# A change to a kernel

A Trainium2 kernel in raw Bass. Each change is traced through the code before it is run; then its result is given, and at the end why.

## The inputs

The reference program's inputs, by name, type and shape:

~~~text
x: float32 [32, 112, 512]
ctx_512: float32 [32, 375, 128]
L0_xattn_Wq: float32 [512, 512]
L0_xattn_Wkv_expand: float32 [1024, 128]
L0_xattn_Wout: float32 [512, 512]
L0_ffn_gate_w: float32 [8, 512]
L0_ffn_expert_fc1: float32 [8, 352, 512]
L0_ffn_expert_fc2: float32 [8, 352, 512]
L0_ffn_expert_proj: float32 [8, 512, 352]
L0_ffn_shared_fc1: float32 [1408, 512]
L0_ffn_shared_fc2: float32 [1408, 512]
L0_ffn_shared_proj: float32 [512, 1408]
L0_ffn_shared_gate_w: float32 [1, 512]
~~~

## The kernel

This version passes the check below. Parts that the changes do not touch are left out, as marked.

~~~python
from contextlib import ExitStack
import numpy as np
import concourse.bass as bass
from concourse import mybir
F32 = mybir.dt.float32
F32R = mybir.dt.float32r
I32 = mybir.dt.int32
ALU = mybir.AluOpType
ACT = mybir.ActivationFunctionType
AX = mybir.AxisListType
P = 128
SEQ = 112
C = 512
KC = C // P
HEADS = 16
HD = C // HEADS
LAT = 128
EXPERTS = 8
TB = 4
PEELED = 3
GT = TB * SEQ
JOB = 512
JT = JOB // P
FE = 352
F_CHUNKS = [(0, 128), (128, 128), (256, 96)]
FS = 1408
SC = FS // P
# ... lines 28 to 30 left out
def at_least(eng, sem, count):
    if isinstance(count, int) and count <= 0:
        return
    eng.wait_ge(sem, count)
# ... lines 35 to 44 left out
class Turns:
# ... lines 46 to 55 left out
    def nth(self, g, j, stage, part=0):
        if stage not in ("xT", "q", "k") and j < 0:
            g, j = g - 1, j + TB
        b = self.bank(stage, part)
        if isinstance(g, int):
            return sum(len(self.of(i, b)) for i in range(g)) + self.of(g, b).index((j, stage, part)) + 1
        all_of = [key for key, _, bank in TURNS if bank == b]
        return sum(len(self.of(i, b)) for i in range(PEELED)) + (g - PEELED) * len(all_of) + all_of.index((j, stage, part)) + 1
    def bank(self, stage, part=0):
        return next(bank for key, _, bank in TURNS if key[1:] == (stage, part))
def build_program(nc, x, ctxT, wq, wkv, wout, gates, w_experts, w_shared, out):
    NB = x.shape[0]
    NG = NB // TB
    NTOK = NB * SEQ
    NJOBS = (2 * NTOK + EXPERTS * (JOB - 1)) // JOB
    LIST = -(-NTOK // JOB) * JOB
    CHUNKS = LIST // JOB
    SLOTS = (EXPERTS - 1) * LIST + (NJOBS - EXPERTS + 1) * JOB
    SLOTS = max(SLOTS, EXPERTS * LIST)
    assert NB % TB == 0 and NG >= 6 and SLOTS % P == 0
    WJ = 2 * KC * FE + 3 * C
    WS = (2 * KC + 4) * P
    ctx = ExitStack()
    with ctx:
# ... lines 80 to 83 left out
        x1_dram = nc.dram_tensor("x1_dram", [NTOK, C], F32).ap()
        normed_dram = nc.dram_tensor("normed_dram", [NTOK, C], F32).ap()
        normedT_dram = nc.dram_tensor("normedT_dram", [NG, P, KC * GT], F32).ap()
        lists_dram = nc.dram_tensor("lists_dram", [SLOTS, 1], I32).ap()
        expert_out_dram = nc.dram_tensor("expert_out_dram", [NJOBS * JOB, C], F32).ap()
        route_dram = nc.dram_tensor("route_dram", [NG, SEQ, 7 * TB], F32).ap()
        psum = ctx.enter_context(nc.psum_tensor("psum", [P, 8, 512], F32))
        def bank(b, rows=P, cols=512):
            return psum[0:rows, b, 0:cols]
        ident = keep("ident", [P, P])
        jobs_i = keep("jobs_i", [1, 2 * NJOBS], I32)
        prefer = keep("prefer", [SEQ, TB, EXPERTS])
        moved = keep("moved", [SEQ, TB, EXPERTS])
        wj_raw = keep("wj_raw", [P, WJ])
# ... lines 98 to 100 left out
        wq_hi, wq_lo = sa("wq_hi", [P, KC, C], F32R), sa("wq_lo", [P, KC, C], F32R)
        wkv_hi, wkv_lo = sa("wkv_hi", [P, 2 * C], F32R), sa("wkv_lo", [P, 2 * C], F32R)
        wout_hi, wout_lo = sa("wout_hi", [P, KC, C], F32R), sa("wout_lo", [P, KC, C], F32R)
# ... lines 104 to 113 left out
        x_in = sa("x_in", [SEQ, TB, C])
        x_res = sa("x_res", [SEQ, 2, C])
        xn1 = sa("xn1", [SEQ, TB, C])
# ... lines 117 to 119 left out
        xT_hi, xT_lo = sa("xT_hi", [P, KC, GT], F32R), sa("xT_lo", [P, KC, GT], F32R)
        ctx_in = sa("ctx_in", [LAT, GT])
        ctx_hi, ctx_lo = sa("ctx_hi", [LAT, GT], F32R), sa("ctx_lo", [LAT, GT], F32R)
        qT, kT = sa("qT", [P, KC, GT]), sa("kT", [P, KC, GT])
        v_sb = sa("v_sb", [SEQ, 2, C])
# ... lines 125 to 134 left out
        x1 = sa("x1", [SEQ, 2, C])
        xn2 = sa("xn2", [SEQ, 2, C])
        xn2T = sa("xn2T", [P, 2, KC, SEQ])
        logits = sa("logits", [SEQ, TB, EXPERTS + 1])
        rt = {n: sa("rt_" + n, [SEQ, TB, EXPERTS]) for n in
              ("z", "e", "p", "eq", "w", "one1", "one2", "rest", "rank", "pick")}
        rt1 = {n: sa("rt1_" + n, [SEQ, TB]) for n in ("m", "s", "r", "w", "g", "ge", "g2")}
        route = sa("route", [SEQ, 7, TB])
        slots_i = sa("slots_i", [SEQ, 2, TB], I32)
        chosen = sa("chosen", [SEQ, TB + 1, EXPERTS])
        jb = {n: sa("jb_" + n, [SEQ, EXPERTS]) for n in ("total", "n", "end", "begin", "rows")}
        job_no = sa("job_no", [1, NJOBS, EXPERTS])
        job_w = sa("job_w", [1, NJOBS, EXPERTS])
        job_f = sa("job_f", [1, 4, NJOBS])
        wkv_raw = sa("wkv_raw", [P, 2 * C])
        phase_a.close()
# ... lines 151 to 182 stand in the diff
            "ctx_loaded ctx_hi_made ctx_split "
            "stats1 rstd1_made xn1_ready stats2 rstd2_made xn2_ready "
            "smax_made max_made scores_done exp_done xT_hi_made attnT_hi_made attnT_split rinv_made rinv_spread "
            "router_z router_exp choice_step choice_ready slot_step slots_ready lists_stored ids_moved stat1_raw stat2_raw z_step "
            "route_stored table_step table_ready pow_step "
            "waits_over phase_a_done").split()
        S = {n: sem(n) for n in names}
        w_loaded = [sem(f"w_loaded{n}") for n in range(3)]
        x_loaded = [sem(f"x_loaded{j}") for j in range(TB)]
        xres_loaded = [sem(f"xres_loaded{i}") for i in range(2)]
        x1_stored = [sem(f"x1_stored{i}") for i in range(2)]
        xn2_stored = [sem(f"xn2_stored{i}") for i in range(2)]
        xn2T_stored = [sem(f"xn2T_stored{i}") for i in range(2)]
# ... lines 196 to 200 left out
        CN = ("wc_hi_made wc_split hc_hi_made hc_split gT_hi_made "
              "proj_c_done y_filled y_emptied y_stored phase_c_done").split()
# ... lines 203 to 205 left out
        BN = ("ws_hi_made ws_split nT_loaded nT_hi_made nT_split hs_hi_made "
              "hs_split proj_s_done shared_filled shared_added base_loaded route_b_loaded slot_b_step slot_b_made "
              "routed_added out_stored").split()
        S.update({n: sem(n) for n in BN})
        ws_loaded = [sem(f"ws_loaded{i}") for i in range(2)]
        routed_loaded = [sem(f"routed_loaded{i}") for i in range(2)]
        filled_b = {b: sem(f"filled_b{b}") for b in range(4, 8)}
# ... lines 213 to 225 left out
        def jobs(eng, body):
            pairs = (NJOBS - 2 - 3) // 2
            for n in range(3):
                body(n, n % 2)
            with eng.Fori(0, pairs) as i:
                body(2 * i + 3, 1)
                body(2 * i + 4, 0)
            for n in range(3 + 2 * pairs, NJOBS):
                body(n, n % 2)
        def last_job(n):
            return isinstance(n, int) and n == NJOBS - 1
        def is_job(n):
            return not isinstance(n, int) or n < NJOBS
# ... lines 239 to 241 left out
        def nth_b(g, i):
            return g * (6 if i % 2 == 0 else 5) + i // 2 + 1
        def wait_h_c(eng, n, i):
            eng.wait_ge(emptied_c[JOB_TURNS["h2"][i]], nth_c(n, "h2", i))
        def wait_h_s(eng, g, i):
            eng.wait_ge(emptied_b[5 + 2 * (i % 2)], nth_b(g, i))
# ... lines 248 to 256 left out
        WEIGHTS = [(wkv, wkv_raw[:, :], wkv_hi[:, :], wkv_lo[:, :])]
        for n, (w, hi, lo) in enumerate(((wq, wq_hi, wq_lo), (wout, wout_hi, wout_lo))):
            WEIGHTS.append((w, wj_raw[:, n * KC * C:(n + 1) * KC * C],
                            hi[:, :, :].rearrange("p k n -> p (k n)"), lo[:, :, :].rearrange("p k n -> p (k n)")))
        def wait_filled(eng, g, j, stage, part=0):
            eng.wait_ge(filled[turns.bank(stage, part)], nth(g, j, stage, part))
        def wait_emptied(eng, g, j, stage, part=0):
            eng.wait_ge(emptied[turns.bank(stage, part)], nth(g, j, stage, part))
# ... lines 265 to 273 left out
        def settled(eng):
            eng.sem_inc(S["waits_over"], 1)
        def is_first(g):
            return isinstance(g, int) and g == 0
# ... lines 278 to 283 left out
        def _(sp):
# ... lines 285 to 296 left out
            sp.dma_start(wj_raw[:, :], w_experts[0]).then_inc(wjraw_loaded[0], 16)
            def body(g):
                if before(g, NG - 1):
                    sp.wait_ge(S["ctx_split"], g + 1)
                    sp.dma_start(ctx_in[:, :], ctxT[bass.ds(g + 1, 1)].rearrange("a p n -> (a p) n")).then_inc(S["ctx_loaded"], 16)
                for j in range(TB):
                    t = g * TB + j
                    if there(g, j, 2):
                        wait_emptied(sp, g, j, "proj")
                        sp.dma_start(x1_rows[bass.ds(t - 2, 1)].rearrange("a s c -> (a s) c"),
                                     x1[:, j % 2, :]).then_inc(x1_stored[j % 2], 16)
                    if there(g, j, 0):
                        sp.dma_start(x_res[:, j % 2, :],
                                     x[bass.ds(t, 1)].rearrange("a s c -> (a s) c")).then_inc(xres_loaded[j % 2], 16)
                    if there(g, j, 3):
                        sp.wait_ge(S["xn2_ready"], t - 2)
                        sp.dma_start(normed_rows[bass.ds(t - 3, 1)].rearrange("a s c -> (a s) c"),
# ... lines 314 to 316 left out
                        sp.dma_start(normedT_dram[bass.ds(g3, 1)].rearrange("a p (k b s) -> (a p) k b s", k=KC, b=TB)[:, :, j3, :],
                                     xn2T[:, (j + 1) % 2, :, :]).then_inc(xn2T_stored[(j + 1) % 2], 16)
                    if before(g, NG - 2):
                        sp.wait_ge(S["xn1_ready"], t + TB + 1)
                        sp.dma_start(x_in[:, j, :],
                                     x[bass.ds(t + 2 * TB, 1)].rearrange("a s c -> (a s) c")).then_inc(x_loaded[j], 16)
                if routes(g):
                    sp.wait_ge(S["slots_ready"], g - 1)
                    sp.dma_start(route_dram[bass.ds(g - 2, 1)].rearrange("a s c -> (a s) c"),
                                 route[:, :, :].rearrange("s f b -> s (f b)")).then_inc(S["route_stored"], 16)
            groups(sp, body, 2)
            for i in range(2):
                sp.wait_ge(x1_stored[i], 16 * NB // 2)
                sp.wait_ge(xn2_stored[i], 16 * NB // 2)
                sp.wait_ge(xn2T_stored[i], 16 * NB // 2)
            sp.wait_ge(S["route_stored"], 16 * NG)
            sp.wait_ge(wjraw_loaded[0], 16)
            sp.wait_ge(S["gates_loaded"], 16)
            sp.sem_inc(S["phase_a_done"], 1)
            lists_of = lists_dram.rearrange("(r p j) a -> r p (j a)", p=P, j=JT)
            rows_of = expert_out_dram.rearrange("(r p j) c -> r p (j c)", p=P, j=JT)
# ... lines 338 to 343 stand in the diff
                settled(sp)
                row = sp.value_load(jobs_i[0:1, bass.ds(n + NJOBS, 1)], min_val=0, max_val=SLOTS // JOB - 1)
                sp.dma_start(job_ids[p][:, :], lists_of[bass.ds(row, 1)].rearrange("a p j -> (a p) j")).then_inc(ids_loaded[p], 16)
            def load_weights(n, p):
                if not (isinstance(n, int) and n < 2):
                    sp.wait_ge(S["wc_split"], 2 * (n - 1))
                settled(sp)
                expert = sp.value_load(jobs_i[0:1, bass.ds(n, 1)], min_val=0, max_val=EXPERTS - 1)
                sp.dma_start(wj_raws[p][:, :], w_experts[bass.ds(expert, 1)].rearrange("a p n -> (a p) n")).then_inc(wjraw_loaded[p], 16)
            load_ids(0, 0)
            load_ids(1, 1)
            load_weights(1, 1)
            def job_body(n, p):
# ... lines 357 to 378 stand in the diff
                    sp.dma_start(out_rows[bass.ds(g - 1, 1)].rearrange("a s b c -> (a s) b c"), base[:, :, :]).then_inc(S["out_stored"], 16)
# ... lines 380 to 390 stand in the diff
            sp.wait_ge(S["shared_added"], TB * NG)
            sp.dma_start(out_rows[NG - 1], base[:, :, :]).then_inc(S["out_stored"], 16)
            sp.wait_ge(S["out_stored"], 16 * NG)
        @block.tensor
        def _(pe):
            def product(out_ap, pairs):
                n, last = 0, 3 * len(pairs) - 1
                for (ah, al), (bh, bl) in pairs:
                    for u, v in ((ah, bh), (ah, bl), (al, bh)):
                        mm = pe.matmul(out_ap, u, v, start=(n == 0), stop=(n == last))
                        n += 1
                return mm
            def take(g, j, stage, part=0):
                count = nth(g, j, stage, part) - 1
                b = turns.bank(stage, part)
                at_least(pe, emptied[b], count)
                return b
            def front(g):
                pe.wait_ge(S["xn1_ready"], (g + 1) * TB)
                for half in ((0, 1), (2, 3)):
# ... lines 411 to 415 left out
                    if is_first(g):
                        pe.wait_ge(S["w_split"], 1)
                    pe.wait_ge(S["ctx_split"], g + 1)
                    for m in half:
                        b, cols = take(g, -1, "k", m), slice(m * P, (m + 1) * P)
                        product(bank(b, P, GT), [((wkv_hi[:, cols], wkv_lo[:, cols]), (ctx_hi[:, :], ctx_lo[:, :]))]).then_inc(filled[b], 1)
                if is_first(g):
# ... lines 423 to 425 left out
                for m in range(KC):
                    b, cols = take(g, -1, "q", m), slice(m * P, (m + 1) * P)
                    product(bank(b, P, GT), [((wq_hi[:, k, cols], wq_lo[:, k, cols]), (xT_hi[:, k, :], xT_lo[:, k, :]))
                                             for k in range(KC)]).then_inc(filled[b], 1)
            def step(g, j):
                t = g * TB + j
                tok = slice(j * SEQ, (j + 1) * SEQ)
                if there(g, j, 0):
                    def masks(i):
                        if not (is_first(g) and j == 0):
# ... lines 436 to 438 left out
                    if is_first(g) and j == 0:
# ... lines 440 to 479 left out
                if there(g, j, 0):
                    b = take(g, j, "value")
                    product(bank(b, SEQ), [((ctx_hi[:, tok], ctx_lo[:, tok]), (wkv_hi[:, C:2 * C], wkv_lo[:, C:2 * C]))]).then_inc(filled[b], 1)
# ... lines 483 to 488 left out
                if there(g, j, 2):
                    if is_first(g):
# ... lines 491 to 495 left out
                if there(g, j, 3):
                    if is_first(g):
# ... lines 498 to 521 left out
            pe.sem_inc(S["phase_a_done"], 1)
            def take_c(n, stage, i):
                b = JOB_TURNS[stage][i]
                at_least(pe, emptied_c[b], nth_c(n, stage, i) - 1)
                return b
            def tokens(n, p, ks):
                for k in ks:
                    if k == 0:
                        pe.wait_ge(gathered[p], times(16 * JT, n, p))
                    b = take_c(n, "xT", k)
                    for j in range(JT):
                        mm = pe.transpose(psum[:, b, j * P:(j + 1) * P], xg[p][:, j, k * P:(k + 1) * P], ident[:, :])
                    mm.then_inc(filled_c[b], 1)
            def hidden(n, p, i):
                at, rows = F_CHUNKS[i]
                for c, stage in enumerate(("h1", "h2")):
                    b = take_c(n, stage, i)
                    pairs = []
                    for k in range(KC):
                        cols = slice(c * KC * FE + k * FE + at, c * KC * FE + k * FE + at + rows)
                        pairs.append(((wj_hi[p][:, cols], wj_lo[p][:, cols]), (gT_hi[:, k, :], gT_lo[:, k, :])))
                    product(bank(b, rows, JOB), pairs).then_inc(filled_c[b], 1)
            def project(n, p, i):
                rows = F_CHUNKS[i][1]
                pe.wait_ge(S["hc_split"], 3 * n + i + 1)
                if i == 0:
                    pe.wait_ge(S["wc_split"], 2 * (n + 1))
                    at_least(pe, S["y_emptied"], JT * n)
                cols = slice(2 * KC * FE + i * C, 2 * KC * FE + (i + 1) * C)
                w_hi, w_lo = wj_hi[p][0:rows, cols], wj_lo[p][0:rows, cols]
                for j in range(JT):
                    tok = slice(j * P, (j + 1) * P)
                    a_hi, a_lo = hc_hi[0:rows, i, tok], hc_lo[0:rows, i, tok]
                    for q, (u, v) in enumerate(((a_hi, w_hi), (a_hi, w_lo), (a_lo, w_hi))):
                        mm = pe.matmul(bank(j), u, v, start=(i == 0 and q == 0), stop=(i == 2 and q == 2))
                mm.then_inc(S["y_filled" if i == 2 else "proj_c_done"], 1)
            def job_body(n, p):
                for k in range(KC):
                    pe.wait_ge(emptied_c[JOB_TURNS["xT"][k]], nth_c(n, "xT", k))
                pe.wait_ge(S["wc_split"], 2 * n + 1)
                hidden(n, p, 0)
                hidden(n, p, 1)
                project(n, p, 0)
                hidden(n, p, 2)
                if not last_job(n):
                    tokens(n + 1, 1 - p, (0, 1))
                project(n, p, 1)
                if not last_job(n):
                    tokens(n + 1, 1 - p, (2, 3))
# ... lines 571 to 577 stand in the diff
                    pe.wait_ge(S["ws_split"], i + 1)
                if i == 0:
                    pe.wait_ge(S["nT_split"], KC * (g + 1))
                for c in range(2):
                    b = 4 + 2 * (i % 2) + c
                    at_least(pe, emptied_b[b], nth_b(g, i) - 1)
# ... lines 584 to 596 stand in the diff
                    for q, (u, v) in enumerate(((a_hi, w_hi), (a_hi, w_lo), (a_lo, w_hi))):
                        mm = pe.matmul(bank(j, SEQ), u, v, start=(i == 0 and q == 0), stop=(i == SC - 1 and q == 2))
                mm.then_inc(S["proj_s_done"], 1)
            def shared_body(g):
                hidden_s(g, 0)
                for i in range(1, SC):
                    hidden_s(g, i)
                    project_s(g, i - 1)
                project_s(g, SC - 1)
            shared_groups(pe, shared_body)
        @block.scalar
        def _(act):
            def weights_hi(n):
                act.wait_ge(w_loaded[n], 16)
                act.activation(WEIGHTS[n][2], WEIGHTS[n][1], ACT.Copy).then_inc(S["w_hi_made"], 1)
            for n in range(3):
                weights_hi(n)
            def body(g):
                if there(g, -1, 0):
                    def evacuate(stage, dst, m):
                        b = turns.bank(stage, m)
                        wait_filled(act, g, -1, stage, m)
                        act.activation(dst[:, m, :], bank(b, P, GT), ACT.Copy).then_inc(emptied[b], 1)
                    if not is_first(g):
                        wait_filled(act, g - 1, -1, "q", 3)
                        act.wait_ge(S["scores_done"], 2 * g * TB)
                    for half in ((0, 1), (2, 3)):
                        for k in half:
                            wait_filled(act, g, -1, "xT", k)
                            act.activation(xT_hi[:, k, :], bank(turns.bank("xT", k), P, GT), ACT.Copy).then_inc(S["xT_hi_made"], 1)
# ... lines 627 to 630 left out
                for j in range(TB):
# ... lines 632 to 636 left out
                    if there(g, j, 1):
# ... lines 638 to 640 left out
                        act.activation(rinv_wide[:, :, :], rinv[:, :].unsqueeze(2).to_broadcast([SEQ, HEADS, HD]), ACT.Copy).then_inc(S["rinv_spread"], 1)
# ... lines 642 to 645 left out
                        act.activation(rinvT[:, :], bank(b, P, GT), ACT.Copy).then_inc(emptied[b], 1)
                        for i in range(4):
                            b = turns.bank("probsT", i)
                            wait_filled(act, g, j, "probsT", i)
                            act.activation(probsT[:, 4 * i:4 * i + 4, :].rearrange("s h q -> s (h q)"), bank(b, SEQ, GT), ACT.Copy).then_inc(emptied[b], 1)
                    if there(g, j, 0):
                        at_least(act, S["rinv_made"], t - 1)
# ... lines 653 to 660 left out
                    if there(g, j, 1):
# ... lines 662 to 664 left out
                        act.activation(aT_hi[:, (j + 1) % 2, :, :].rearrange("p k s -> p (k s)"), attnT[:, :], ACT.Copy).then_inc(S["attnT_hi_made"], 1)
            groups(act, body, 0)
            act.wait_ge(S["exp_done"], 2 * NB)
            act.sem_inc(S["phase_a_done"], 1)
            def tokens_hi(n, ks):
                for k in ks:
                    if k == 0 and not (isinstance(n, int) and n == 0):
                        act.wait_ge(filled_c[5], nth_c(n - 1, "h2", 2))
                    b = JOB_TURNS["xT"][k]
                    act.wait_ge(filled_c[b], nth_c(n, "xT", k))
                    act.activation(gT_hi[:, k, :], bank(b), ACT.Copy).then_inc(S["gT_hi_made"], 1)
            def silu_c_of(n, i):
                rows = F_CHUNKS[i][1]
                b = JOB_TURNS["h1"][i]
                if not (isinstance(n, int) and n == 0):
                    wait_h_c(act, n - 1, i)
                act.wait_ge(filled_c[b], nth_c(n, "h1", i))
                act.activation(silu_c[0:rows, i, :], bank(b, rows), ACT.Silu).then_inc(emptied_c[b], 1)
            def h_hi_of(n, i):
                rows = F_CHUNKS[i][1]
                if not (isinstance(n, int) and n == 0):
# ... lines 686 to 691 stand in the diff
                silu_c_of(n, 1)
                h_hi_of(n, 1)
                silu_c_of(n, 2)
                if not last_job(n):
                    tokens_hi(n + 1, (0, 1))
# ... lines 697 to 702 stand in the diff
                for j in range(2):
                    act.activation(y_c[:, j, :], bank(j), ACT.Copy).then_inc(S["y_emptied"], 1)
            act.wait_ge(S["phase_a_done"], 5)
            act.wait_ge(wjraw_loaded[0], 16)
            for part in W_PARTS:
                act.activation(wj_hi[0][:, part], wj_raw[:, part], ACT.Copy).then_inc(S["wc_hi_made"], 1)
            tokens_hi(0, range(KC))
# ... lines 710 to 725 stand in the diff
                    act.activation(silu_s[:, :], bank(b, P, GT), ACT.Silu).then_inc(emptied_b[b], 1)
# ... lines 727 to 742 stand in the diff
            pool.memset(ident[:, :], 0.0).then_inc(S["pow_step"], 1)
            pool.memset(mask_f[:, :], 0.0).then_inc(S["pow_step"], 1)
            pool.memset(before_f[:, :], 1.0).then_inc(S["pow_step"], 1)
            pool.memset(neg_half[:, :], -0.5).then_inc(S["consts_made"], 1)
            pool.memset(ones_f[:, :], 1.0).then_inc(S["consts_made"], 1)
            pool.memset(zero_ids[:, :], 0).then_inc(S["consts_made"], 1)
            pool.iota(token_id[:, :], pattern=[[SEQ, TB]], base=0, channel_multiplier=1).then_inc(S["consts_made"], 1)
            pool.wait_ge(S["pow_step"], 3)
            pool.affine_select(out=ident[:, :], in_=ident[:, :], compare_op=ALU.not_equal, fill=1.0, base=0,
                               pattern=[[-1, P]], channel_multiplier=1).then_inc(S["consts_made"], 1)
            pool.affine_select(out=mask_f[:, :], in_=mask_f[:, :], compare_op=ALU.is_ge, fill=MASKED, base=0,
                               pattern=[[0, TB], [-1, SEQ]], channel_multiplier=1).then_inc(S["consts_made"], 1)
            pool.affine_select(out=before_f[:, :], in_=before_f[:, :], compare_op=ALU.is_gt, fill=0.0, base=0,
# ... lines 756 to 758 left out
            def inverse_root(mv, rs, slot, stats_sem, made_sem, n):
                at_least(pool, S[made_sem], 2 * n - 2)
# ... lines 761 to 765 left out
            def split_context(g):
                if not is_first(g):
# ... lines 768 to 772 left out
                pool.tensor_tensor(ctx_lo[:, :], ctx_in[:, :], ctx_hi[:, :].bitcast(F32), ALU.subtract).then_inc(S["ctx_split"], 1)
# ... lines 774 to 776 left out
            def body(g):
# ... lines 778 to 785 left out
                if routes(g):
# ... lines 787 to 790 left out
                    for c in range(2):
                        for b in range(TB):
                            pool.indirect_dma_start(out=lists_dram, out_offset=bass.IndirectOffsetOnAxis(ap=slots_i[:, c, b:b + 1], axis=0),
# ... lines 794 to 796 left out
                    pool.tensor_scalar(token_id[:, :], token_id[:, :], float(GT), 1.0, ALU.add, ALU.mult).then_inc(S["ids_moved"], 1)
                    pool.wait_ge(S["ids_moved"], g - 1)
            groups(pool, body, 1)
            pool.sem_inc(S["phase_a_done"], 1)
            pool.wait_ge(S["phase_a_done"], 5)
            def split_hi(n, p):
                pool.wait_ge(wjraw_loaded[p], times(16, n, p))
                if not (isinstance(n, int) and n < 2):
                    pool.wait_ge(S["y_filled"], n - 1)
# ... lines 806 to 808 left out
                for part in W_PARTS:
                    pool.tensor_scalar(wj_hi[p][:, part], wj_raws[p][:, part], 1.0, 0.0, ALU.mult, ALU.add).then_inc(S["wc_hi_made"], 1)
            def gather(n, p):
# ... lines 812 to 815 left out
                pool.wait_ge(ids_loaded[p], times(16, n, p))
                settled(pool)
                for j in range(JT):
                    pool.indirect_dma_start(out=xg[p][:, j, :], out_offset=None, in_=normed_dram,
                                            in_offset=bass.IndirectOffsetOnAxis(ap=job_ids[p][:, j:j + 1], axis=0)).then_inc(gathered[p], 16)
            gather(0, 0)
            gather(1, 1)
            def job_body(n, p):
                if not last_job(n):
                    split_hi(n + 1, 1 - p)
                if is_job(n + 2):
                    gather(n + 2, p)
            jobs(pool, job_body)
# ... lines 829 to 835 stand in the diff
                    pool.wait_ge(S["slot_b_made"], g + 1)
                    settled(pool)
                    for c in range(2):
                        pool.indirect_dma_start(out=routed[:, b % 2, c, :], out_offset=None, in_=expert_out_dram,
                                                in_offset=bass.IndirectOffsetOnAxis(ap=slot_b[:, c, b:b + 1], axis=0)).then_inc(routed_loaded[b % 2], 16)
            shared_groups(pool, shared_body)
        @block.vector
        def _(dve):
            dve.wait_ge(S["consts_made"], 7)
            dve.tensor_copy(ident_r[:, :], ident[0:SEQ, 0:SEQ]).then_inc(S["consts_copied"], 1)
            dve.tensor_copy(mask_r[:, :], mask_f[:, :]).then_inc(S["consts_copied"], 1)
            for e in range(EXPERTS):
                dve.memset(prefer[:, :, e:e + 1], float(EXPERTS - e)).then_inc(S["consts_copied"], 1)
                dve.memset(list_at[:, :, e:e + 1], float(e * LIST)).then_inc(S["consts_copied"], 1)
            dve.memset(chosen[:, :, :], 0.0).then_inc(S["consts_copied"], 1)
            for n in range(NJOBS):
                dve.memset(job_no[:, n, :], float(n)).then_inc(S["consts_copied"], 1)
            CONSTS = 2 + 2 * EXPERTS + 1 + NJOBS
            def stats(src, stat, mv, slot, raw_sem, done_sem, n):
                at_least(dve, S[done_sem], n - 1)
# ... lines 856 to 859 left out
            def normalise(dst, src, mv, rs, slot):
                return dve.tensor_scalar(dst, src, mv[:, slot, 0:1], rs[:, slot, 1:2], ALU.subtract, ALU.mult)
            def stats1(j, n, loads):
                at_least(dve, S["xn1_ready"], n - 2)
# ... lines 864 to 868 left out
            def weights_lo(n):
                _, raw, hi, lo = WEIGHTS[n]
                dve.wait_ge(S["w_hi_made"], n + 1)
                dve.tensor_tensor(lo, raw, hi.bitcast(F32), ALU.subtract).then_inc(S["w_split"], 1)
# ... lines 873 to 883 left out
            def front(g):
                for k in range(KC):
                    b = turns.bank("xT", k)
                    dve.wait_ge(S["xT_hi_made"], g * KC + k + 1)
                    dve.tensor_tensor(xT_lo[:, k, :], bank(b, P, GT), xT_hi[:, k, :].bitcast(F32), ALU.subtract).then_inc(emptied[b], 1)
            def step(g, j):
# ... lines 890 to 906 left out
                if there(g, j, 0):
                    for i in range(2):
                        dve.wait_ge(S["scores_done"], 2 * t + i + 1)
                        scores = psum[0:SEQ, 2 * i:2 * i + 2, 0:GT].rearrange("s r (m k) -> s r m k", m=4)
# ... lines 911 to 913 left out
                if there(g, j, 1):
                    at_least(dve, S["attnT_split"], t - 1)
# ... lines 916 to 918 left out
                    dve.tensor_tensor(attnT[:, :], bank(b, P, GT), rinvT[:, :], ALU.mult).then_inc(emptied[b], 1)
# ... lines 920 to 923 left out
                if there(g, j, 3):
# ... lines 925 to 929 left out
                    dve.tensor_copy(xn2T[:, (j + 1) % 2, :, :].rearrange("p k s -> p (k s)"), bank(b, P, GT)).then_inc(emptied[b], 1)
# ... lines 931 to 936 left out
                if there(g, j, 2):
# ... lines 938 to 940 left out
                    at_least(dve, S["xn2_ready"], t - 3)
# ... lines 942 to 944 left out
                if there(g, j, 3):
                    at_least(dve, S["router_z"], 2 * (g - 1) if j < 3 else 2 * g)
# ... lines 947 to 949 left out
                if j == 2 and routes(g):
                    b = turns.bank("rank")
                    wait_filled(dve, g, j, "rank")
                    at_least(dve, S["slot_step"], (g - 2) * SLOT_STEPS)
# ... lines 954 to 958 left out
                if there(g, j, 1):
                    dve.wait_ge(S["attnT_hi_made"], t)
                    hi = aT_hi[:, (j + 1) % 2, :, :].rearrange("p k s -> p (k s)")
                    dve.tensor_tensor(aT_lo[:, (j + 1) % 2, :, :].rearrange("p k s -> p (k s)"), attnT[:, :],
                                      hi.bitcast(F32), ALU.subtract).then_inc(S["attnT_split"], 1)
# ... lines 964 to 973 left out
            def route_z(g):
# ... lines 975 to 977 left out
                dve.tensor_tensor(rt["z"][:, :, :], logits[:, :, 0:EXPERTS], spread(rt1["m"][:, :]), ALU.subtract).then_inc(S["router_z"], 1)
                dve.tensor_copy(rt1["g"][:, :], logits[:, :, EXPERTS]).then_inc(S["router_z"], 1)
            CHOICE_STEPS = (10, 11)
            def choose(g, half):
# ... lines 982 to 986 left out
                at_least(dve, S["choice_ready"], g - 1)
# ... lines 988 to 1013 left out
            def place(g):
# ... lines 1015 to 1023 left out
                dve.sem_inc(S["slots_ready"], 1)
# ... lines 1025 to 1041 left out
            link(dve.tensor_tensor(jb["begin"][:, :], jb["end"][:, :], jb["n"][:, :], ALU.subtract))
            job_shape = [1, NJOBS, EXPERTS]
# ... lines 1044 to 1049 left out
            link(dve.tensor_tensor(job_f[:, 2, :], job_no[:, :, 0], job_f[:, 1, :], ALU.subtract))
# ... lines 1051 to 1053 left out
            for b in range(TB):
                link(dve.tensor_tensor(moved[:, b, :], jb["rows"][:, :], list_at[:, b, :], ALU.subtract))
            link(dve.tensor_copy(jobs_i[:, 0:NJOBS], job_f[:, 0, :]))
            link(dve.tensor_copy(jobs_i[:, NJOBS:2 * NJOBS], job_f[:, 2, :]))
            dve.sem_inc(S["table_ready"], 1)
            dve.sem_inc(S["phase_a_done"], 1)
            def tokens_lo(n, ks):
                for k in ks:
                    b = JOB_TURNS["xT"][k]
                    dve.wait_ge(S["gT_hi_made"], KC * n + k + 1)
                    dve.tensor_tensor(gT_lo[:, k, :], bank(b), gT_hi[:, k, :].bitcast(F32), ALU.subtract).then_inc(emptied_c[b], 1)
            def h_of(n, i):
                rows = F_CHUNKS[i][1]
                b = JOB_TURNS["h2"][i]
                at_least(dve, S["hc_split"], 3 * (n - 1) + i + 1)
                dve.wait_ge(emptied_c[JOB_TURNS["h1"][i]], nth_c(n, "h1", i))
                dve.wait_ge(filled_c[b], nth_c(n, "h2", i))
                dve.tensor_tensor(h_c[0:rows, i, :], bank(b, rows), silu_c[0:rows, i, :], ALU.mult).then_inc(emptied_c[b], 1)
            def h_lo_of(n, i):
                rows = F_CHUNKS[i][1]
                dve.wait_ge(S["hc_hi_made"], 3 * n + i + 1)
                dve.tensor_tensor(hc_lo[0:rows, i, :], h_c[0:rows, i, :], hc_hi[0:rows, i, :].bitcast(F32), ALU.subtract).then_inc(S["hc_split"], 1)
            def split_lo(n, p, part):
# ... lines 1077 to 1082 stand in the diff
                    h_lo_of(n, i)
                    if not last_job(n):
                        split_lo(n + 1, 1 - p, i)
                h_of(n, 2)
                if not last_job(n):
                    tokens_lo(n + 1, (0, 1))
# ... lines 1089 to 1094 stand in the diff
                for j in range(2, JT):
                    dve.tensor_copy(y_c[:, j, :], bank(j)).then_inc(S["y_emptied"], 1)
            dve.wait_ge(S["phase_a_done"], 5)
            split_lo(0, 0, 0)
            split_lo(0, 0, 1)
            tokens_lo(0, range(KC))
# ... lines 1101 to 1125 stand in the diff
                        link, count = chain("slot_b_step", 8 * g)
                        for c in range(2):
                            link(dve.tensor_tensor(hit[:, :, :], prefer[:, :, :], spread(route_b[:, (5 + c) * TB:(6 + c) * TB]), ALU.is_equal))
                            link(dve.tensor_tensor(hit[:, :, :], hit[:, :, :], moved[:, :, :], ALU.mult))
                            link(dve.tensor_reduce(shift[:, :], hit[:, :, :], AX.X, ALU.add))
                            link(dve.tensor_tensor(place_f[:, c, :], route_b[:, (3 + c) * TB:(4 + c) * TB], shift[:, :], ALU.add))
                        dve.tensor_copy(slot_b[:, :, :], place_f[:, :, :]).then_inc(S["slot_b_made"], 1)
                    if 4 <= i < 4 + TB:
                        b = i - 4
                        dve.wait_ge(S["base_loaded"], 16 * (g + 1))
                        dve.wait_ge(routed_loaded[b % 2], 32 * (2 * g + b // 2 + 1))
                        for c in range(2):
                            dve.scalar_tensor_tensor(base[:, b, :], routed[:, b % 2, c, :], route_b[:, c * TB + b:c * TB + b + 1], base[:, b, :],
                                                     ALU.mult, ALU.add).then_inc(S["routed_added"], 1)
                            dve.wait_ge(S["routed_added"], 2 * (TB * g + b) + c + 1)
                if not (isinstance(g, int) and g == NG - 1):
                    split_nT_lo(g + 1)
                dve.wait_ge(S["proj_s_done"], SC * (g + 1))
# ... lines 1144 to 1152 stand in the diff
    return np.ascontiguousarray(w.reshape(k, w.shape[0] // k, w.shape[1]).transpose(1, 0, 2).reshape(w.shape[0] // k, -1))
def lay_out(x, ctx_512, L0_xattn_Wq, L0_xattn_Wkv_expand, L0_xattn_Wout, L0_ffn_gate_w, L0_ffn_expert_fc1,
            L0_ffn_expert_fc2, L0_ffn_expert_proj, L0_ffn_shared_fc1, L0_ffn_shared_fc2, L0_ffn_shared_proj,
            L0_ffn_shared_gate_w):
    f = [np.asarray(a) for a in (x, ctx_512, L0_xattn_Wq, L0_xattn_Wkv_expand, L0_xattn_Wout, L0_ffn_gate_w,
                                 L0_ffn_expert_fc1, L0_ffn_expert_fc2, L0_ffn_expert_proj, L0_ffn_shared_fc1,
                                 L0_ffn_shared_fc2, L0_ffn_shared_proj, L0_ffn_shared_gate_w)]
    x, ctx, wq, wkv, wout, gate, e1, e2, ep, s1, s2, sp, sg = f
    nb = x.shape[0]
    ctxT = np.ascontiguousarray(ctx[:, :SEQ].reshape(nb // TB, TB * SEQ, LAT).transpose(0, 2, 1))
    gates = chunked(np.concatenate([gate, sg], 0).T, KC)
    w_experts = np.zeros((EXPERTS, P, 2 * KC * FE + 3 * C), x.dtype)
    for e in range(EXPERTS):
        w_experts[e, :, 0:KC * FE] = chunked(e1[e].T, KC)
        w_experts[e, :, KC * FE:2 * KC * FE] = chunked(e2[e].T, KC)
        for i, (at, n) in enumerate(F_CHUNKS):
            w_experts[e, :n, 2 * KC * FE + i * C:2 * KC * FE + (i + 1) * C] = ep[e].T[at:at + n]
    w_shared = np.zeros((SC, P, (2 * KC + 4) * P), x.dtype)
    for i in range(SC):
        rows = slice(i * P, (i + 1) * P)
        w_shared[i, :, 0:KC * P] = chunked(s1[rows].T, KC)
        w_shared[i, :, KC * P:2 * KC * P] = chunked(s2[rows].T, KC)
        w_shared[i, :, 2 * KC * P:] = sp.T[rows]
    return {"x": np.ascontiguousarray(x), "ctxT": ctxT, "wq": chunked(wq.T, KC), "wkv": np.ascontiguousarray(wkv.T),
            "wout": chunked(wout.T, KC), "gates": gates, "w_experts": w_experts, "w_shared": w_shared}
def kernel(**inputs):
# ... lines 1179 to 1183 left out
    for name in _INS:
        arrays["in_" + name] = laid[name]
        args.append(nc.dram_tensor("in_" + name, laid[name].shape, mybir.dt.from_np(laid[name].dtype), kind="ExternalInput").ap())
    args.append(nc.dram_tensor("out_x", laid["x"].shape, F32, kind="ExternalOutput").ap())
# ... lines 1188 to 1190 left out
~~~

## The check

Each version is built for the chip and then run in the instruction-level simulator with its race detector on. The run must end, and the outputs must be finite and agree with the reference within bounds. A version can fail by a data race, a semaphore race, a deadlock, NaN or inf, wrong values, a read of memory that it has not written, or a refusal by the build. The simulator fills memory that was never written with NaN and refuses most reads of bytes that still belong to an earlier tile.

## Change 1, to the kernel above

~~~diff
--- before.py
+++ after.py
@@ -151,32 +151,34 @@
         phase_c = ExitStack()
         def sc(name, shape, dt=F32):
             return phase_c.enter_context(nc.sbuf_tensor(name, shape, dt))
+        y_c = sc("y_c", [P, JT, C])
         wj_raws = [wj_raw, sc("wj_raw1", [P, WJ])]
         wj_hi = [sc(f"wj_hi{i}", [P, WJ], F32R) for i in range(2)]
         wj_lo = [sc(f"wj_lo{i}", [P, WJ], F32R) for i in range(2)]
         job_ids = [sc(f"job_ids{i}", [P, JT], I32) for i in range(2)]
-        xg = [sc(f"xg{i}", [P, JT, C]) for i in range(2)]
         gT_hi, gT_lo = sc("gT_hi", [P, KC, JOB], F32R), sc("gT_lo", [P, KC, JOB], F32R)
         silu_c = sc("silu_c", [P, 3, JOB])
         h_c = sc("h_c", [P, 3, JOB])
         hc_hi, hc_lo = sc("hc_hi", [P, 3, JOB], F32R), sc("hc_lo", [P, 3, JOB], F32R)
-        y_c = sc("y_c", [P, JT, C])
+        xg = [sc(f"xg{i}", [P, JT, C]) for i in range(2)]
         phase_c.close()
         phase_b = ExitStack()
         def sb(name, shape, dt=F32):
             return phase_b.enter_context(nc.sbuf_tensor(name, shape, dt))
-        ws_hi, ws_lo = sb("ws_hi", [P, SC, WS], F32R), sb("ws_lo", [P, SC, WS], F32R)
-        nT_in = sb("nT_in", [P, KC * GT])
-        nT_hi, nT_lo = sb("nT_hi", [P, KC, GT], F32R), sb("nT_lo", [P, KC, GT], F32R)
+        base = sb("base", [SEQ, TB, C])
+        ws_rest = [sb(n, [P, SC - 1, WS], F32R) for n in ("ws_hi", "ws_lo")]
         silu_s = sb("silu_s", [P, GT])
         h_s = sb("h_s", [P, GT])
         hs_hi, hs_lo = sb("hs_hi", [P, 2, GT], F32R), sb("hs_lo", [P, 2, GT], F32R)
-        base = sb("base", [SEQ, TB, C])
         routed = sb("routed", [SEQ, 2, 2, C])
         route_b = sb("route_b", [SEQ, 7 * TB])
         hit, shift = sb("hit", [SEQ, TB, EXPERTS]), sb("shift", [SEQ, TB])
         place_f = sb("place_f", [SEQ, 2, TB])
         slot_b = sb("slot_b", [SEQ, 2, TB], I32)
+        ws_first = [sb(n, [P, WS], F32R) for n in ("ws_hi0", "ws_lo0")]
+        nT_in = sb("nT_in", [P, KC * GT])
+        nT_hi, nT_lo = sb("nT_hi", [P, KC, GT], F32R), sb("nT_lo", [P, KC, GT], F32R)
+        ws_hi, ws_lo = [[ws_first[part][:, :]] + [ws_rest[part][:, i, :] for i in range(SC - 1)] for part in range(2)]
         phase_b.close()
         names = (
             "w_hi_made w_split gates_loaded consts_made consts_copied lists_zeroed "
@@ -338,6 +340,10 @@
             sp.wait_ge(S["table_ready"], 1)
             sp.wait_ge(S["lists_stored"], 16 * 2 * TB * NG)
             sp.wait_ge(S["phase_a_done"], 5)
+            def load_group(g):
+                if not is_first(g):
+                    sp.wait_ge(S["nT_split"], KC * g)
+                sp.dma_start(nT_in[:, :], normedT_dram[bass.ds(g, 1)].rearrange("a p n -> (a p) n")).then_inc(S["nT_loaded"], 16)
             def load_ids(n, p):
                 if not (isinstance(n, int) and n < 2):
                     sp.wait_ge(gathered[p], times(16 * JT, n - 2, p))
@@ -357,22 +363,19 @@
                 if is_job(n + 2):
                     load_ids(n + 2, p)
                     load_weights(n + 2, p)
+                if last_job(n):
+                    sp.wait_ge(S["wc_split"], 2 * NJOBS)
+                    for i in range(2):
+                        sp.dma_start(wj_raw[:, i * WS:(i + 1) * WS], w_shared[i]).then_inc(ws_loaded[i], 16)
+                    load_group(0)
                 sp.wait_ge(S["y_emptied"], JT * (n + 1))
                 sp.dma_start(rows_of[bass.ds(n, 1)].rearrange("a p n -> (a p) n"),
                              y_c[:, :, :].rearrange("p j c -> p (j c)")).then_inc(S["y_stored"], 16)
             jobs(sp, job_body)
             sp.wait_ge(S["y_stored"], 16 * NJOBS)
-            sp.wait_ge(S["wc_split"], 2 * NJOBS)
-            for i in range(2):
-                sp.dma_start(wj_raw[:, i * WS:(i + 1) * WS], w_shared[i]).then_inc(ws_loaded[i], 16)
-            sp.sem_inc(S["phase_c_done"], 1)
-            sp.wait_ge(S["phase_c_done"], 5)
+            sp.wait_ge(S["phase_c_done"], 4)
             out_rows = out.rearrange("(g b) s c -> g s b c", b=TB)
             x1_groups = x1_dram.rearrange("(g b s) c -> g s b c", b=TB, s=SEQ)
-            def load_group(g):
-                if not is_first(g):
-                    sp.wait_ge(S["nT_split"], KC * g)
-                sp.dma_start(nT_in[:, :], normedT_dram[bass.ds(g, 1)].rearrange("a p n -> (a p) n")).then_inc(S["nT_loaded"], 16)
             def load_base(g):
                 if not is_first(g):
                     sp.wait_ge(S["shared_added"], TB * g)
@@ -380,11 +383,11 @@
                     sp.wait_ge(S["out_stored"], 16 * g)
                 sp.dma_start(base[:, :, :], x1_groups[bass.ds(g, 1)].rearrange("a s b c -> (a s) b c")).then_inc(S["base_loaded"], 16)
                 sp.dma_start(route_b[:, :], route_dram[bass.ds(g, 1)].rearrange("a s n -> (a s) n")).then_inc(S["route_b_loaded"], 16)
-            load_group(0)
-            load_base(0)
             for i in range(2, SC):
                 sp.wait_ge(S["ws_split"], i - 1)
                 sp.dma_start(wj_raw[:, (i % 2) * WS:(i % 2 + 1) * WS], w_shared[i]).then_inc(ws_loaded[i % 2], 16)
+                if i == 2:
+                    load_base(0)
             with sp.Fori(1, NG) as g:
                 load_group(g)
                 load_base(g)
@@ -571,7 +574,7 @@
                 project(n, p, 2)
             tokens(0, 0, range(KC))
             jobs(pe, job_body)
-            pe.wait_ge(S["y_emptied"], JT * NJOBS)
+            pe.wait_ge(S["y_filled"], NJOBS)
             pe.sem_inc(S["phase_c_done"], 1)
             def hidden_s(g, i):
                 if is_first(g):
@@ -584,13 +587,16 @@
                     pairs = []
                     for k in range(KC):
                         cols = slice((c * KC + k) * P, (c * KC + k + 1) * P)
-                        pairs.append(((ws_hi[:, i, cols], ws_lo[:, i, cols]), (nT_hi[:, k, :], nT_lo[:, k, :])))
+                        pairs.append(((ws_hi[i][:, cols], ws_lo[i][:, cols]), (nT_hi[:, k, :], nT_lo[:, k, :])))
                     product(bank(b, P, GT), pairs).then_inc(filled_b[b], 1)
             def project_s(g, i):
                 pe.wait_ge(S["hs_split"], SC * g + i + 1)
                 if i == 0:
-                    at_least(pe, S["shared_added"], TB * g)
-                w_hi, w_lo = ws_hi[:, i, 2 * KC * P:WS], ws_lo[:, i, 2 * KC * P:WS]
+                    if is_first(g):
+                        pe.wait_ge(S["y_emptied"], JT * NJOBS)
+                    else:
+                        pe.wait_ge(S["shared_added"], TB * g)
+                w_hi, w_lo = ws_hi[i][:, 2 * KC * P:WS], ws_lo[i][:, 2 * KC * P:WS]
                 for j in range(TB):
                     tok = slice(j * SEQ, (j + 1) * SEQ)
                     a_hi, a_lo = hs_hi[:, i % 2, tok], hs_lo[:, i % 2, tok]
@@ -686,6 +692,16 @@
                     act.wait_ge(S["y_filled"], n)
                 wait_h_c(act, n, i)
                 act.activation(hc_hi[0:rows, i, :], h_c[0:rows, i, :], ACT.Copy).then_inc(S["hc_hi_made"], 1)
+            def split_ws_hi(i):
+                act.wait_ge(ws_loaded[i % 2], 16 * (i // 2 + 1))
+                act.activation(ws_hi[i], wj_raw[:, (i % 2) * WS:(i % 2 + 1) * WS], ACT.Copy).then_inc(S["ws_hi_made"], 1)
+            def split_nT_hi(g):
+                for k in range(KC):
+                    if k == 0:
+                        if not is_first(g):
+                            act.wait_ge(filled_b[5], nth_b(g - 1, SC - 1))
+                        act.wait_ge(S["nT_loaded"], 16 * (g + 1))
+                    act.activation(nT_hi[:, k, :], nT_in[:, k * GT:(k + 1) * GT], ACT.Copy).then_inc(S["nT_hi_made"], 1)
             def job_body(n, p):
                 silu_c_of(n, 0)
                 h_hi_of(n, 0)
@@ -697,6 +713,9 @@
                 h_hi_of(n, 2)
                 if not last_job(n):
                     tokens_hi(n + 1, (2, 3))
+                if last_job(n):
+                    split_ws_hi(0)
+                    split_nT_hi(0)
                 if not (isinstance(n, int) and n == 0):
                     act.wait_ge(S["y_stored"], 16 * n)
                 act.wait_ge(S["y_filled"], n + 1)
@@ -710,16 +729,11 @@
             jobs(act, job_body)
             act.wait_ge(S["y_emptied"], JT * NJOBS)
             act.sem_inc(S["phase_c_done"], 1)
-            def split_nT_hi(g):
-                for k in range(KC):
-                    if k == 0:
-                        if not is_first(g):
-                            act.wait_ge(filled_b[5], nth_b(g - 1, SC - 1))
-                        act.wait_ge(S["nT_loaded"], 16 * (g + 1))
-                    act.activation(nT_hi[:, k, :], nT_in[:, k * GT:(k + 1) * GT], ACT.Copy).then_inc(S["nT_hi_made"], 1)
             def shared_body(g):
                 for i in range(SC):
                     b = 4 + 2 * (i % 2)
+                    if is_first(g) and i + 1 < SC:
+                        split_ws_hi(i + 1)
                     if not (is_first(g) and i == 0):
                         wait_h_s(act, *((g, i - 1) if i else (g - 1, SC - 1)))
                     act.wait_ge(filled_b[b], nth_b(g, i))
@@ -727,16 +741,9 @@
                     at_least(act, S["proj_s_done"], SC * g + i - 1)
                     wait_h_s(act, g, i)
                     act.activation(hs_hi[:, i % 2, :], h_s[:, :], ACT.Copy).then_inc(S["hs_hi_made"], 1)
-                    if is_first(g) and i + 1 < SC:
-                        split_ws_hi(i + 1)
                 if not (isinstance(g, int) and g == NG - 1):
                     split_nT_hi(g + 1)
-            def split_ws_hi(i):
-                act.wait_ge(ws_loaded[i % 2], 16 * (i // 2 + 1))
-                act.activation(ws_hi[:, i, :], wj_raw[:, (i % 2) * WS:(i % 2 + 1) * WS], ACT.Copy).then_inc(S["ws_hi_made"], 1)
-            act.wait_ge(S["phase_c_done"], 5)
-            split_ws_hi(0)
-            split_nT_hi(0)
+            act.wait_ge(S["phase_c_done"], 4)
             shared_groups(act, shared_body)
         @block.gpsimd
         def _(pool):
@@ -829,7 +836,8 @@
             for n in (NJOBS - 2, NJOBS - 1):
                 pool.wait_ge(gathered[n % 2], times(16 * JT, n, n % 2))
             pool.sem_inc(S["phase_c_done"], 1)
-            pool.wait_ge(S["phase_c_done"], 5)
+            pool.wait_ge(S["phase_c_done"], 4)
+            pool.wait_ge(S["y_stored"], 16 * NJOBS)
             def shared_body(g):
                 for b in range(TB):
                     at_least(pool, S["routed_added"], 2 * (TB * g + b - 1))
@@ -1077,6 +1085,14 @@
                 dve.wait_ge(S["wc_hi_made"], 2 * n + part + 1)
                 cols = W_PARTS[part]
                 dve.tensor_tensor(wj_lo[p][:, cols], wj_raws[p][:, cols], wj_hi[p][:, cols].bitcast(F32), ALU.subtract).then_inc(S["wc_split"], 1)
+            def split_ws_lo(i):
+                raw = wj_raw[:, (i % 2) * WS:(i % 2 + 1) * WS]
+                dve.wait_ge(S["ws_hi_made"], i + 1)
+                dve.tensor_tensor(ws_lo[i], raw, ws_hi[i].bitcast(F32), ALU.subtract).then_inc(S["ws_split"], 1)
+            def split_nT_lo(g):
+                for k in range(KC):
+                    dve.wait_ge(S["nT_hi_made"], KC * g + k + 1)
+                    dve.tensor_tensor(nT_lo[:, k, :], nT_in[:, k * GT:(k + 1) * GT], nT_hi[:, k, :].bitcast(F32), ALU.subtract).then_inc(S["nT_split"], 1)
             def job_body(n, p):
                 for i in range(2):
                     h_of(n, i)
@@ -1089,6 +1105,9 @@
                 h_lo_of(n, 2)
                 if not last_job(n):
                     tokens_lo(n + 1, (2, 3))
+                if last_job(n):
+                    split_ws_lo(0)
+                    split_nT_lo(0)
                 if not (isinstance(n, int) and n == 0):
                     dve.wait_ge(S["y_stored"], 16 * n)
                 dve.wait_ge(S["y_filled"], n + 1)
@@ -1101,25 +1120,17 @@
             jobs(dve, job_body)
             dve.wait_ge(S["y_emptied"], JT * NJOBS)
             dve.sem_inc(S["phase_c_done"], 1)
-            def split_ws_lo(i):
-                raw = wj_raw[:, (i % 2) * WS:(i % 2 + 1) * WS]
-                dve.wait_ge(S["ws_hi_made"], i + 1)
-                dve.tensor_tensor(ws_lo[:, i, :], raw, ws_hi[:, i, :].bitcast(F32), ALU.subtract).then_inc(S["ws_split"], 1)
-            def split_nT_lo(g):
-                for k in range(KC):
-                    dve.wait_ge(S["nT_hi_made"], KC * g + k + 1)
-                    dve.tensor_tensor(nT_lo[:, k, :], nT_in[:, k * GT:(k + 1) * GT], nT_hi[:, k, :].bitcast(F32), ALU.subtract).then_inc(S["nT_split"], 1)
             def shared_body(g):
                 for i in range(SC):
                     b = 5 + 2 * (i % 2)
+                    if is_first(g) and i + 1 < SC:
+                        split_ws_lo(i + 1)
                     at_least(dve, S["hs_split"], SC * g + i)
                     dve.wait_ge(emptied_b[b - 1], nth_b(g, i))
                     dve.wait_ge(filled_b[b], nth_b(g, i))
                     dve.tensor_tensor(h_s[:, :], bank(b, P, GT), silu_s[:, :], ALU.mult).then_inc(emptied_b[b], 1)
                     dve.wait_ge(S["hs_hi_made"], SC * g + i + 1)
                     dve.tensor_tensor(hs_lo[:, i % 2, :], h_s[:, :], hs_hi[:, i % 2, :].bitcast(F32), ALU.subtract).then_inc(S["hs_split"], 1)
-                    if is_first(g) and i + 1 < SC:
-                        split_ws_lo(i + 1)
                     if i == 1:
                         at_least(dve, S["routed_added"], 2 * TB * g)
                         dve.wait_ge(S["route_b_loaded"], 16 * (g + 1))
@@ -1144,9 +1155,7 @@
                 for b in range(TB):
                     dve.scalar_tensor_tensor(base[:, b, :], bank(b, SEQ), route_b[:, 2 * TB + b:2 * TB + b + 1], base[:, b, :],
                                              ALU.mult, ALU.add).then_inc(S["shared_added"], 1)
-            dve.wait_ge(S["phase_c_done"], 5)
-            split_ws_lo(0)
-            split_nT_lo(0)
+            dve.wait_ge(S["phase_c_done"], 4)
             shared_groups(dve, shared_body)
 _INS = ["x", "ctxT", "wq", "wkv", "wout", "gates", "w_experts", "w_shared"]
 def chunked(w, k):
~~~

### Trace

1. Hunks, in order.
   - SBUF, phase C: `y_c` moves to the front and `xg` to the end.
   - SBUF, phase B: `base` goes first. `ws_hi`/`ws_lo` become lists, with chunk 0 in `ws_hi0`/`ws_lo0` and the other 10 in `ws_rest`. `ws_first`, `nT_in`, `nT_hi`, `nT_lo` go last.
   - SP: `load_group` is defined earlier. The last job issues `w_shared[0..1]` and `load_group(0)`. SP's `phase_c_done` increment is gone and its wait is 4. `load_base(0)` follows the load of chunk 2.
   - PE: waits `y_filled` in place of `y_emptied`, indexes the lists, and waits `y_emptied` in `project_s(0, 0)`.
   - ACT: `split_ws_hi(0)` and `split_nT_hi(0)` enter the last job, `split_ws_hi(i + 1)` moves to the head of each trip, barrier 4.
   - Pool: barrier 4 plus a `y_stored` wait.
   - DVE: mirrors ACT; barrier 4.

2. Phase C layout, bytes per partition from the end of the kept tensors: `y_c` 0-8192; `wj_raw1` (4352 x 4 = 17408) to 25600; `wj_hi` to 60416; `wj_lo` to 95232; `job_ids` to 95264; `gT` pair to 111648; `silu_c` to 117792; `h_c` to 123936; `hc_hi` to 130080; `hc_lo` to 136224; `xg0` to 144416; `xg1` to 152608. Padding of the small tensors moves this by a few dozen bytes at most.

3. Phase B: `base` 0-8192; `ws_rest` hi (10 x 1536 x 4 = 61440) to 69632, lo to 131072; `silu_s` to 132864; `h_s` to 134656; `hs` pair to 141824; `routed` to 150016; the small tensors to 150336; `ws_hi0` to 156480; `ws_lo0` to 162624; `nT_in` to 169792; `nT_hi` to 176960; `nT_lo` to 184128. The sum of sizes is the old sum (10 + 1 chunks = 11), so space does not grow.

4. What do the early writes hit in live phase C data? `nT_in`, `nT_hi`, `nT_lo` and `ws_lo0` start above 152608, so no phase C tensor is there. Only `ws_hi0` (150336-156480) overlaps the tail of `xg1`. ACT writes it after `h_hi_of(n, 2)` of the last job, which follows `act.wait_ge(filled_c[b], nth_c(n, "h1", i))` for i = 2. PE issues the transposes of the last two jobs before that matmul, and the Trainium skill says matmuls complete in program order. The gathers into `xg` were awaited by `pe.wait_ge(gathered[p], ...)`. Closed for either parity of NJOBS.

5. Some of those high addresses held phase A data. SP, ACT, Pool and DVE all pass `phase_a_done` 5 before their phase C work, and SP drains its phase A stores before its increment. `normedT_dram` is complete by the `xn2T_stored` waits. Closed.

6. Is `wj_raw` free at the early load? SP waits `S["wc_split"], 2 * NJOBS`. DVE makes two per job, the last two from `split_lo(n + 1, 1 - p, i)` in job NJOBS-2. Each lo split waits `wc_hi_made`, so the hi reads are over too. 2 x 1536 = 3072 columns fit in 4352. The last job is always peeled: `range(3 + 2 * pairs, NJOBS)` has two or three members. Closed.

7. Can the last job deadlock? ACT blocks in `split_ws_hi(0)` on `ws_loaded[0]`. SP reaches that load after job NJOBS-2's `y_emptied` wait, which ACT and DVE met at the end of their own job NJOBS-2. `project(n, p, 2)` needs `hc_split` 3n+3, which DVE gives before `split_ws_lo(0)`. The ACT and DVE copies then need `y_stored` 16n, the previous job's store, and `y_filled` n+1. No cycle.

8. PE has no wait on the full barrier, so it may run `hidden_s(0, 0)` into banks 4 and 5 early. Who still reads them? Before `project(n, p, 2)` PE waited `S["hc_split"], 3 * n + i + 1` with i = 2. That `h_lo_of` waited `hc_hi_made`, ACT's `hc_hi` waited the h2 evacuation, and `h_of` waited the h1 evacuation. All job h banks, and the xT banks before them, are read out. The remaining `y_c` copies read banks 0-3. The bank table `JOB_TURNS` is left out, but every use of it is covered by these evacuations. `hidden_s(0, 1)` needs `ws_split` 2, which DVE makes after its barrier. Banks 0-3 are first rewritten in `project_s(0, 0)`, after `pe.wait_ge(S["y_emptied"], JT * NJOBS)`. No bank collision, a case for which the Trainium skill (PSUM page) warns of a hardware error.

9. Operands of `hidden_s(0, 0)`: `ws_split` 1 and `nT_split` 4 come from DVE in the last job, each after the corresponding ACT hi part. ACT's `nT_hi` waits `nT_loaded` 16, from `load_group(0)`. So everything PE reads has been written.

10. Barrier of 4: increments come from PE, ACT, Pool and DVE, and all four printed waits say 4. PE's increment follows `y_filled` NJOBS, hence all reads of `wj_hi`, `wj_lo` and `hc`. ACT and DVE wait `y_emptied` in full. Pool waits both last gathers, so `job_ids` is idle and the gathers' writes of `xg` are over. `ws_hi[1]` at 8192-14336 lands on `wj_raw1`, whose last read is in `wc_split`. `silu_s`, `h_s` and `hs` land on `hc_lo`/`xg0` after the barrier.

11. The barrier no longer implies the y stores. `y_c` 0-8192 is covered only by `base`; `ws_rest` begins exactly at 8192. SP loads `base` after its own `y_stored` 16 * NJOBS wait, and DVE touches `base` only after `base_loaded`. `expert_out_dram` is read only by Pool, after its added `pool.wait_ge(S["y_stored"], 16 * NJOBS)`. Closed.

12. Trips of group 0.
    - i = 0: ACT splits chunk 1 (`ws_loaded[1]` 16, already issued), DVE raises `ws_split` to 2, and then silu/h of chunk 0 proceed on `filled_b[4]` and `filled_b[5]`.
    - i = 1: ACT needs `ws_loaded[0]` 32. SP loads chunk 2 on `ws_split` 1, so it is on its way.
    - i = 5: ACT needs chunk 6. SP waits `ws_split` 5, given by DVE at the head of i = 3.
    - i = 9: chunk 10 needs `ws_split` 9, given at the head of i = 7. At i = 10 nothing is split.
    - PE `hidden_s(i)` needs `ws_split` i+1, from DVE's trip i-1 before its h work. `proj_s_done` i-1 for ACT needs `project_s(i - 2)`, already reachable.
    
    Each raw slot is overwritten only after its lo split. No cycle and no mixed counts.

13. `load_base(0)` now follows chunk 2's load. DVE first wants `route_b_loaded` at i = 1; SP by then needs only its own `y_stored` 16 * NJOBS wait, the barrier and `ws_split` 1, the last two past. `base_loaded` is wanted at i = 4. `load_base(0)` waits on nothing in group 0, as its waits sit under `not is_first(g)`. In the Fori, `load_group(1)` waits `nT_split` 4, then `nT_loaded` reaches 32 in order.

14. Builder side: list members are APs of [P, WS], sliced with `[:, cols]` and bitcast as other APs here are (`hi.bitcast(F32)`). They remain F32R written by ACT and DVE, so the matmul dtypes are unchanged. Shapes match: 1536 against 1536. `split_ws_hi` and the rest are defined before `jobs(...)` runs. No tensor name is doubled.

15. Weighing: no fault was found. The riskiest new accesses are ACT's early write of `ws_hi0` over `xg1`, closed by `act.wait_ge(filled_c[b], nth_c(n, "h1", i))`, and PE's early write of banks 4 and 5, closed by the `hc_split` wait in `project`. What is left is risk from omitted lines such as the bank table. The forecast is a pass.

Verdict before the run: it passes the check (chance of passing: 90 in 100).

### Result

The version passed the check.

## Why change 1 passed

A near version failed with a data race:

~~~text
RaceCondition: Single-core race (core 0)
WRITE(ws_hi0) without proper synchronization with prior op READ(hc_lo) which is PE instruction #5745, but this WRITE is only synchronized with PE instructions through #5733.
Prior Instruction I-4025 :  PE Matmult out=[dt.float32@psum_set+1536:[[4096, 128], [1, 512]]] in=[dt.float32r@wj_hi0_set+3328:[[4352, 128], [1, 512]], dt.float32r@hc_lo_set+896:[[1536, 128], [1, 128]]] start_tensor_calc=False stop_tensor_calc=False tile_size=(128, 128) tile_position=(0, 0)  update:S[proj_c_done]++1
[cut]
~~~

From that version to this one:

~~~diff
--- before.py
+++ after.py
@@ -157,9 +157,9 @@
         wj_lo = [sc(f"wj_lo{i}", [P, WJ], F32R) for i in range(2)]
         job_ids = [sc(f"job_ids{i}", [P, JT], I32) for i in range(2)]
-        xg = [sc(f"xg{i}", [P, JT, C]) for i in range(2)]
         gT_hi, gT_lo = sc("gT_hi", [P, KC, JOB], F32R), sc("gT_lo", [P, KC, JOB], F32R)
         silu_c = sc("silu_c", [P, 3, JOB])
         h_c = sc("h_c", [P, 3, JOB])
         hc_hi, hc_lo = sc("hc_hi", [P, 3, JOB], F32R), sc("hc_lo", [P, 3, JOB], F32R)
+        xg = [sc(f"xg{i}", [P, JT, C]) for i in range(2)]
         phase_c.close()
         phase_b = ExitStack()
~~~

The riskiest spot is ACT's early `split_ws_hi(0)` in the last job, issued before that job's `project` matmuls are known to be finished. By the printed sizes `ws_hi0` occupies bytes 150336-156480 and phase C ends at 152608, so its low part lies on whatever phase C allocates last.

Here that is `xg1` (144416-152608). Its last transposes precede `hidden(n, p, 2)` on PE, and ACT has waited for that through `act.wait_ge(filled_c[b], nth_c(n, "h1", i))`. The Trainium skill states that matmuls complete in program order. PE had also waited for the gathers.

In the near version `xg` precedes `gT_hi`, so `hc_lo` is last, at 146464-152608. `ws_hi0` then covers it from element 968. The message names the read at `hc_lo_set+896`, 128 wide, so elements 896-1023, with update `proj_c_done`. That fits the last matmul of `project(n, p, 1)`. PE is covered only through #5733. The 12 instructions to #5745 equal the 4 x 3 matmuls of that call, so #5733 is likely the last of `hidden(n, p, 2)`.

The deciding rule, an overlapping write must be ordered after the earlier read, comes from the message; the overlap comes from the code.

On a chip. No chip run of this version is shown, and a pass in the simulator leaves that open.

The trace in hindsight. The forecast was right. Step 4 decided it: it found that "Only `ws_hi0`" overlaps live phase C data, namely `xg1`, and closed that with ACT's `filled_c` wait and PE's program order. Recounted, the totals 152608 and 150336 hold, and the near version's message agrees with that address arithmetic. Step 8 rested partly on the left-out bank table `JOB_TURNS`. The pass settles, for the simulator, the doubts about the early matmuls into banks 4 and 5, the barrier of 4 and the delayed `load_base(0)`.

To carry over. When next-phase work is moved ahead of a phase barrier over reused SBUF, add up both layouts and check, for each early written tensor, that the writer's waits cover the last reader of the bytes beneath it; reordering allocations alone can decide this.
